# Layer-1 attention loop: scores issued two tiles ahead, probability transposes handled one PSUM bank at a time, next batch's Q/K projections moved one trip earlier

A Trainium2 kernel in raw Bass, reviewed for correctness before it was run.

## The reference

~~~python
import numpy as np
import jax
import jax.numpy as jnp
def _softmax(x, axis=-1):
    return jax.nn.softmax(x, axis=axis)
def _gelu(x):
    return jax.nn.gelu(x, approximate=True)
def _silu(x):
    return jax.nn.silu(x)
def _sigmoid(x):
    return jax.nn.sigmoid(x)
def _layernorm(x, axis=-1, eps=1e-05):
    m = jnp.mean(x, axis=axis, keepdims=True)
    v = jnp.var(x, axis=axis, keepdims=True)
    return (x - m) / jnp.sqrt(v + eps)
def _scatter_add(tgt, idx, src, axis=0):
    return tgt.at[idx].add(src)
def _segment_sum(src, seg, n):
    return jax.ops.segment_sum(src, seg, n)
kernel_name = 'mk_prb_d2_jaxref_r8_fef1eb'
def setup_inputs(seed: int=0):
    np.random.seed(seed)
    _w = jnp.asarray
    def _L0_attn_setup():
        import jax, jax.numpy as jnp
        import numpy as np
        B, L, H, N = (4, 512, 128, 64)
        LN_EPS = 1e-05
        def _s4d_kernel(log_A_real, A_imag, C_re, C_im, log_dt, length):
            A = -jnp.exp(log_A_real) + 1j * A_imag
            dt = jnp.exp(log_dt)[:, None]
            dtA = dt * A
            C = C_re + 1j * C_im
            Ct = C * (jnp.exp(dtA) - 1.0) / A
            l = jnp.arange(length, dtype=jnp.float32)
            V = jnp.exp(dtA[:, :, None] * l[None, None, :])
            K = 2.0 * jnp.real(jnp.einsum('hn,hnl->hl', Ct, V))
            return K
        key = jax.random.key(seed)
        ks = jax.random.split(key, 6)
        x = jax.random.normal(ks[0], (B, L, H), dtype=jnp.float32)
        log_A_real = jnp.log(0.5 * jnp.ones((H, N), dtype=jnp.float32))
        A_imag = jnp.broadcast_to(jnp.pi * jnp.arange(N, dtype=jnp.float32), (H, N))
        C_re = jax.random.normal(ks[1], (H, N), dtype=jnp.float32) * 0.5
        C_im = jax.random.normal(ks[2], (H, N), dtype=jnp.float32) * 0.5
        u = jax.random.uniform(ks[3], (H,), dtype=jnp.float32)
        log_dt = u * (jnp.log(0.1) - jnp.log(0.001)) + jnp.log(0.001)
        D = jax.random.normal(ks[4], (H,), dtype=jnp.float32)
        ln_w = jnp.ones((H,), dtype=jnp.float32)
        ln_b = jnp.zeros((H,), dtype=jnp.float32)
        return {'x': x, 'log_A_real': log_A_real, 'A_imag': A_imag, 'C_re': C_re, 'C_im': C_im, 'log_dt': log_dt, 'D': D, 'ln_w': ln_w, 'ln_b': ln_b}
    _L0_attn_in = _L0_attn_setup()
    def _L0_ffn_setup():
        import jax, jax.numpy as jnp
        import numpy as np
        EMB_DIM = 128
        HIDDEN = int(2 / 3 * 4 * EMB_DIM)
        NUM_EXPERTS = 8
        TOP_K = 2
        B, S = (4, 128)
        key = jax.random.key(seed)
        ks = jax.random.split(key, 5)
        sc = 1.0 / np.sqrt(EMB_DIM)
        sh = 1.0 / np.sqrt(HIDDEN)
        return {'x': jax.random.normal(ks[0], (B, S, EMB_DIM), dtype=jnp.float32), 'Wg': jax.random.normal(ks[1], (NUM_EXPERTS, EMB_DIM), dtype=jnp.float32) * sc, 'W1': jax.random.normal(ks[2], (NUM_EXPERTS, HIDDEN, EMB_DIM), dtype=jnp.float32) * sc, 'W2': jax.random.normal(ks[3], (NUM_EXPERTS, HIDDEN, EMB_DIM), dtype=jnp.float32) * sc, 'W3': jax.random.normal(ks[4], (NUM_EXPERTS, EMB_DIM, HIDDEN), dtype=jnp.float32) * sh}
    _L0_ffn_in = _L0_ffn_setup()
    def _L1_attn_setup():
        import jax, jax.numpy as jnp
        import numpy as np
        OUT_DIM = 128
        key = jax.random.key(seed)
        k1, k2, k3, k4 = jax.random.split(key, 4)
        B, N, D = (4, 256, 128)
        s = 1.0 / np.sqrt(D)
        return {'x': jax.random.normal(k1, (B, N, D), dtype=jnp.float32), 'W_query': jax.random.normal(k2, (D, OUT_DIM), dtype=jnp.float32) * s, 'W_key': jax.random.normal(k3, (D, OUT_DIM), dtype=jnp.float32) * s, 'W_value': jax.random.normal(k4, (D, OUT_DIM), dtype=jnp.float32) * s}
    _L1_attn_in = _L1_attn_setup()
    def _L1_ffn_setup():
        import jax, jax.numpy as jnp
        import numpy as np
        MAX_THRESHOLD = 0.125
        key = jax.random.key(seed)
        ks = jax.random.split(key, 5)
        B, S, D, FF, E = (2, 256, 128, 512, 8)
        sd = 1.0 / np.sqrt(D)
        sf = 1.0 / np.sqrt(FF)
        return {'inputs': jax.random.normal(ks[0], (B, S, D), dtype=jnp.float32), 'Wg': jax.random.normal(ks[1], (D, E), dtype=jnp.float32) * sd, 'bg': jnp.zeros((E,), dtype=jnp.float32), 'Wt': jax.random.normal(ks[2], (D, 1), dtype=jnp.float32) * sd, 'bt': jnp.zeros((1,), dtype=jnp.float32), 'W1': jax.random.normal(ks[3], (E, D, FF), dtype=jnp.float32) * sd, 'b1': jnp.zeros((E, FF), dtype=jnp.float32), 'W2': jax.random.normal(ks[4], (E, FF, D), dtype=jnp.float32) * sf, 'b2': jnp.zeros((E, D), dtype=jnp.float32)}
    _L1_ffn_in = _L1_ffn_setup()
    _d = {'L0_attn_x': _L0_attn_in['x'], 'L0_attn_log_A_real': _L0_attn_in['log_A_real'], 'L0_attn_A_imag': _L0_attn_in['A_imag'], 'L0_attn_C_re': _L0_attn_in['C_re'], 'L0_attn_C_im': _L0_attn_in['C_im'], 'L0_attn_log_dt': _L0_attn_in['log_dt'], 'L0_attn_D': _L0_attn_in['D'], 'L0_attn_ln_w': _L0_attn_in['ln_w'], 'L0_attn_ln_b': _L0_attn_in['ln_b'], 'L0_ffn_Wg': _L0_ffn_in['Wg'], 'L0_ffn_W1': _L0_ffn_in['W1'], 'L0_ffn_W2': _L0_ffn_in['W2'], 'L0_ffn_W3': _L0_ffn_in['W3'], 'L1_attn_W_query': _L1_attn_in['W_query'], 'L1_attn_W_key': _L1_attn_in['W_key'], 'L1_attn_W_value': _L1_attn_in['W_value'], 'L1_ffn_Wg': _L1_ffn_in['Wg'], 'L1_ffn_bg': _L1_ffn_in['bg'], 'L1_ffn_Wt': _L1_ffn_in['Wt'], 'L1_ffn_bt': _L1_ffn_in['bt'], 'L1_ffn_W1': _L1_ffn_in['W1'], 'L1_ffn_b1': _L1_ffn_in['b1'], 'L1_ffn_W2': _L1_ffn_in['W2'], 'L1_ffn_b2': _L1_ffn_in['b2']}
    _x0 = _d['L0_attn_x']
    _d['L0_attn_x'] = jax.random.normal(jax.random.fold_in(jax.random.key(seed), 1), (4, 1024, 128), dtype=_x0.dtype)
    del _x0
    return _d
def reference(L0_attn_x, L0_attn_log_A_real, L0_attn_A_imag, L0_attn_C_re, L0_attn_C_im, L0_attn_log_dt, L0_attn_D, L0_attn_ln_w, L0_attn_ln_b, L0_ffn_Wg, L0_ffn_W1, L0_ffn_W2, L0_ffn_W3, L1_attn_W_query, L1_attn_W_key, L1_attn_W_value, L1_ffn_Wg, L1_ffn_bg, L1_ffn_Wt, L1_ffn_bt, L1_ffn_W1, L1_ffn_b1, L1_ffn_W2, L1_ffn_b2):
    def _L0_attn_ref(x, log_A_real, A_imag, C_re, C_im, log_dt, D, ln_w, ln_b):
        import jax, jax.numpy as jnp
        import numpy as np
        B, L, H, N = (4, 512, 128, 64)
        LN_EPS = 1e-05
        def _s4d_kernel(log_A_real, A_imag, C_re, C_im, log_dt, length):
            A = -jnp.exp(log_A_real) + 1j * A_imag
            dt = jnp.exp(log_dt)[:, None]
            dtA = dt * A
            C = C_re + 1j * C_im
            Ct = C * (jnp.exp(dtA) - 1.0) / A
            l = jnp.arange(length, dtype=jnp.float32)
            V = jnp.exp(dtA[:, :, None] * l[None, None, :])
            K = 2.0 * jnp.real(jnp.einsum('hn,hnl->hl', Ct, V))
            return K
        b, length, h = x.shape
        K = _s4d_kernel(log_A_real, A_imag, C_re, C_im, log_dt, length)
        n = 2 * length
        Xf = jnp.fft.rfft(x, n=n, axis=1)
        Kf = jnp.fft.rfft(K, n=n, axis=1)
        y = jnp.fft.irfft(Xf * Kf.T[None, :, :], n=n, axis=1)[:, :length, :]
        z = y + x * D[None, None, :]
        r = x + z
        mu = jnp.mean(r, axis=-1, keepdims=True)
        var = jnp.var(r, axis=-1, keepdims=True)
        out = (r - mu) * jax.lax.rsqrt(var + LN_EPS) * ln_w + ln_b
        return out
    def _L0_ffn_ref(x, Wg, W1, W2, W3):
        import jax, jax.numpy as jnp
        import numpy as np
        EMB_DIM = 128
        HIDDEN = int(2 / 3 * 4 * EMB_DIM)
        NUM_EXPERTS = 8
        TOP_K = 2
        B, S = (4, 128)
        gate_logits = jnp.einsum('bsd,ed->bse', x, Wg)
        top_v, top_i = jax.lax.top_k(gate_logits, TOP_K)
        mask = jnp.any(top_i[..., :, None] == jnp.arange(NUM_EXPERTS), axis=-2)
        sparse_logits = jnp.where(mask, gate_logits, -jnp.inf)
        gating = jax.nn.softmax(sparse_logits, axis=-1)
        h1 = jnp.einsum('bsd,ehd->bseh', x, W1)
        h2 = jnp.einsum('bsd,ehd->bseh', x, W2)
        hidden = jax.nn.silu(h1) * h2
        expert_out = jnp.einsum('bseh,edh->bsed', hidden, W3)
        return jnp.einsum('bsed,bse->bsd', expert_out, gating)
    def _L1_attn_ref(x, W_query, W_key, W_value):
        import jax, jax.numpy as jnp
        import numpy as np
        OUT_DIM = 128
        q = jnp.einsum('bnd,de->bne', x, W_query)
        k = jnp.einsum('bnd,de->bne', x, W_key)
        v = jnp.einsum('bnd,de->bne', x, W_value)
        sqrt_d = jnp.sqrt(jnp.asarray(OUT_DIM, dtype=jnp.float32))
        scores = jnp.einsum('bie,bje->bij', q, k) / sqrt_d
        attn = jax.nn.softmax(scores, axis=1)
        return jnp.einsum('bij,bie->bje', attn, v)
    def _L1_ffn_ref(inputs, Wg, bg, Wt, bt, W1, b1, W2, b2):
        import jax, jax.numpy as jnp
        import numpy as np
        MAX_THRESHOLD = 0.125
        x = inputs.reshape(-1, inputs.shape[-1])
        gate = jax.nn.softmax(x @ Wg + bg, axis=-1)
        thr = jax.nn.sigmoid(x @ Wt + bt) * MAX_THRESHOLD
        adapted = gate - thr
        mask = (adapted >= 0).astype(x.dtype)
        w = adapted * mask
        s = jnp.sum(w, axis=-1, keepdims=True)
        s = jnp.where(s == 0, jnp.ones_like(s), s)
        w = w / s
        h = jax.nn.gelu(jnp.einsum('td,edf->etf', x, W1) + b1[:, None, :])
        eo = jnp.einsum('etf,efd->etd', h, W2) + b2[:, None, :]
        out = jnp.einsum('te,etd->td', w, eo)
        return out.reshape(inputs.shape)
    x = L0_attn_x
    xn = _layernorm(x, axis=-1)
    x = x + _L0_attn_ref(xn, L0_attn_log_A_real, L0_attn_A_imag, L0_attn_C_re, L0_attn_C_im, L0_attn_log_dt, L0_attn_D, L0_attn_ln_w, L0_attn_ln_b) + _L0_ffn_ref(xn, L0_ffn_Wg, L0_ffn_W1, L0_ffn_W2, L0_ffn_W3)
    xn = _layernorm(x, axis=-1)
    x = x + _L1_attn_ref(xn, L1_attn_W_query, L1_attn_W_key, L1_attn_W_value) + _L1_ffn_ref(xn, L1_ffn_Wg, L1_ffn_bg, L1_ffn_Wt, L1_ffn_bt, L1_ffn_W1, L1_ffn_b1, L1_ffn_W2, L1_ffn_b2)
    return x
_drawn_inputs = setup_inputs
def setup_inputs(seed=0):
    import zlib
    import numpy as np
    out = dict(_drawn_inputs(seed))
    spreads = {'L0_attn_log_A_real': (-0.6931471824645996, 0.6),
     'L0_attn_ln_w': (1.0, 0.2),
     'L0_attn_ln_b': (0.0, 0.1),
     'L1_ffn_bg': (0.0, 0.365),
     'L1_ffn_b1': (0.0, 0.372),
     'L1_ffn_b2': (0.0, 0.1)}
    factors = {}
    for name, (base, spread) in spreads.items():
        noise = np.random.default_rng([zlib.crc32(name.encode()), seed]).standard_normal(out[name].shape)
        drawn = base * np.exp(spread * noise) if base else spread * noise
        out[name] = jnp.asarray(drawn.astype(out[name].dtype))
    for name, factor in factors.items():
        out[name] = (out[name] * factor).astype(out[name].dtype)
    return out
~~~

## The kernel before

This version passed the check below.

Parts that the change does not touch are left out, as marked.

~~~python
import math
from contextlib import ExitStack
import numpy as np
import concourse.bass as bass
from concourse import mybir
F32 = mybir.dt.float32
F32R = mybir.dt.float32r
ALU = mybir.AluOpType
ACT = mybir.ActivationFunctionType
AX = mybir.AxisListType
B, L, H = 4, 1024, 128
N = 64
P = 128
G = L // P
W = B * P
E = 8
HID0 = 341
J0 = -(-HID0 // P)
HID1 = 512
J1 = HID1 // P
LN_EPS = 1e-5
THRESHOLD = 0.125
UN = E * J0
GW = 10
UN1 = E * J1
QKV, GATE1 = 2 * E * HID1, 2 * E * HID1 + 3 * P
SCALE = float(1.0 / np.sqrt(np.float32(H)))
CHUNK_STEPS = 13
LO = 32
LAGS = 2 * LO
HH = H // 2
CH = HH // G
C = 512
CT = C // P
M = C // P
MAGIC = 1.5 * 2.0 ** 23
MAGIC_13 = 1.5 * 2.0 ** 10
TWO_PI = 6.283185
# ... lines 39 to 43 left out
class Tally:
    def __init__(self, sem):
        self.sem, self.base, self.n = sem, 0, 0
    def mark(self, instruction):
        instruction.then_inc(self.sem, 1)
        self.n += 1
        return self.base + self.n
    def enter(self, start, index, per_turn):
        self.base, self.n, self.per_turn, self.start = start + index * per_turn, 0, per_turn, start
# ... lines 53 to 55 left out
def program(nc, x, state_params, log_dt, skip, ln_w, ln_b, wg0, w1_0, w2_0, w3_0, lag_row,
            dft_fwd, dft_inv, wqkv, wg1, gate_bias, w1_1, b1, w2_1, b2, out):
    ctx = ExitStack()
    with ctx:
        def sb(name, shape, dt=F32):
            return ctx.enter_context(nc.sbuf_tensor(name, shape, dt))
        def sem(name):
            return ctx.enter_context(nc.semaphore(name))
        kernel_dram = nc.dram_tensor("kernel_dram", (H, LO, LO), F32).ap()
        gates_dram = nc.dram_tensor("gates_dram", (2, G * B, E, P), F32).ap()
        WCOLS = 2 * E * HID1 + 3 * P + GW + 6
# ... lines 67 to 69 left out
        acc = sb("acc", [P, G, W])
        ident = sb("ident", [P, P])
        stats = sb("stats", [P, 2 * B, 6])
        mv = sb("mv", [P, G * B, 2])
# ... lines 74 to 90 left out
        def tmp(name, shape, dt=F32):
            return phase.enter_context(nc.sbuf_tensor(name, shape, dt))
# ... lines 93 to 132 left out
        v_lo = tmp("v_lo", [P, G, P], F32R)
        prob = tmp("prob", [P, 2, L])
        pt_hi = tmp("pt_hi", [P, G, C], F32R)
        pt_lo = tmp("pt_lo", [P, G, C], F32R)
        sm = tmp("sm", [P, 2, 4])
        phase.close()
# ... lines 139 to 147 left out
        T = G * B
        lg, eq, k2, oh1, oh2 = (tk[:, i * T * E:(i + 1) * T * E].rearrange("p (t e) -> p t e", e=E) for i in range(5))
        m1, p1, m2, p2 = (tk[:, 5 * T * E + i * T:5 * T * E + (i + 1) * T] for i in range(4))
        ps = ctx.enter_context(nc.psum_tensor("ps", [P, 8, W], F32))
# ... lines 152 to 233 left out
        qkv_hi_done = sem("qkv_hi_done")
        qkv_lo_done = sem("qkv_lo_done")
        s_done = sem("s_done")
        max_done = sem("max_done")
        exp1_done = sem("exp1_done")
        prob_done = sem("prob_done")
        pt_done = sem("pt_done")
        pt_hi_done = sem("pt_hi_done")
        pt_lo_done = sem("pt_lo_done")
        pv_done = sem("pv_done")
        pv_copied = sem("pv_copied")
# ... lines 245 to 249 left out
        join1_done = sem("join1_done")
        gate1_in0 = sem("gate1_in0")
        gate1_in1 = sem("gate1_in1")
        gate1_in2 = sem("gate1_in2")
        gate1_in3 = sem("gate1_in3")
        final_done = sem("final_done")
        added_done = sem("added_done")
        stored = [sem(f"stored{n}") for n in range(2)]
        row_step = sem("row_step")
        gate1_in = [gate1_in0, gate1_in1, gate1_in2, gate1_in3]
        xs_in = [xs_in0, xs_in1]
        wst1_in = [wst1_in0, wst1_in1]
        block = ctx.enter_context(nc.Block())
        W2C, W3C = E * HID0, 2 * E * HID0
        HALF = 2 * HID0
        pieces0 = []
        for n in range(E // 2):
            pieces0.append((w1_0[:, n * HALF:(n + 1) * HALF], n * HALF, P, HALF))
            pieces0.append((w2_0[:, n * HALF:(n + 1) * HALF], W2C + n * HALF, P, HALF))
            if n == 0:
                for j in range(J0):
                    f = min(P, HID0 - j * P)
                    pieces0.append((w3_0[:, j * P:j * P + f, :].rearrange("e f d -> f e d"),
                                    W3C + j * E * P, f, E * P))
        pieces1 = [(wqkv, lambda a: a.rearrange("p (k e) -> p k e", k=3), QKV, 3 * P), (wg1, lambda a: a, GATE1, GW)]
        for e in range(E):
            pieces1.append((w1_1[e], lambda a: a, e * HID1, HID1))
            pieces1.append((w2_1[e].rearrange("(j f) d -> f j d", j=J1), lambda a: a.rearrange("p (j d) -> p j d", j=J1),
                            E * HID1 + e * HID1, HID1))
        def qkv_dst(qk, v, i):
            return qk[:, i // 2, (i % 2) * C:(i % 2 + 1) * C] if i < 4 else v[:, 4 * (i - 4):4 * (i - 3)]
        def qkv_src(n):
            bank = ps[:, 6 + n % 2]
            return bank if n % 6 < 4 else bank.rearrange("p (t e) -> p t e", t=4)
        def w3_col(e, j):
            return W3C + (j * E + e) * P
        @block.sync
        def _(sp):
            sp.sem_inc(k_stored, 32)
            sp.dma_start(small[:], state_params).then_inc(small_in, 16)
            for half in range(2):
                sp.dma_start(ks[half * N:(half + 1) * N, 0, :],
                             log_dt[half * HH:(half + 1) * HH].partition_broadcast(N)).then_inc(small_in, 16)
            sp.dma_start(consts[:], lag_row.partition_broadcast(P)).then_inc(small_in, 16)
            sp.dma_start(wg0_sb[:], wg0).then_inc(small_in, 16)
            for g in range(G):
                sp.dma_start(xn[:, g, :].rearrange("p (b h) -> p b h", b=B),
                             x[:, g * P:(g + 1) * P, :].rearrange("b p h -> p b h")).then_inc(x_in, 16)
            for n, (src, col, rows, cols) in enumerate(pieces0):
                if n >= 2:
                    sp.wait_ge(w_lo_done, n - 1)
                dst = wst[0:rows, n % 2, 0:cols]
                if len(src.shape) == 3:
                    dst = dst.rearrange("p (e d) -> p e d", e=E)
                sp.dma_start(dst, src).then_inc(wst_in[n % 2], 16)
            sp.wait_ge(gates_turned, 1)
            sp.dma_start(gates_dram[0].rearrange("(a t) e p -> (t e) a p", a=2), gates_t[:]).then_inc(gates_out, 16)
            sp.wait_ge(gates_out, 16)
            def gate_load(g, e):
                src = gates_dram[0, bass.ds(g * B, B), e, :].partition_broadcast(P)
                sp.dma_start(gate_row[:, e % 4, :].rearrange("p (b t) -> p b t", b=B), src).then_inc(gate_in[e % 4], 16)
            for e in range(4):
                gate_load(0, e)
            def expert_loads(g, last):
                for e in range(E):
# ... lines 315 to 319 left out
                    sp.wait_ge(part_done, g * E + e + 1)
                    if not (last and e >= 4):
                        if e < 4:
                            gate_load(g, e + 4)
                        else:
                            gate_load(g + 1, e - 4)
            with sp.Fori(0, G - 1) as g:
# ... lines 327 to 358 left out
            def gate1_loads(g, last):
                for e in range(E):
# ... lines 361 to 363 left out
                    elif not last:
                        gate1_load(g + 1, e - 4)
                    if last and e < G - 1:
                        store(e)
            def store(g):
# ... lines 369 to 378 left out
        def _(pool):
            nc.gpsimd.memset(ident[:], 0.0).then_inc(pool_step, 1)
            pool.wait_ge(pool_step, 1)
            nc.gpsimd.affine_select(out=ident[:], in_=ident[:], compare_op=ALU.not_equal, fill=1.0, base=0,
                                    pattern=[[-1, P]], channel_multiplier=1).then_inc(ident_done, 1)
            for n, (_, col, rows, cols) in enumerate(pieces0):
# ... lines 385 to 387 left out
            def low_parts(g, first=False):
                for u in range(UN):
                    e, j = divmod(u, J0)
                    f = min(P, HID0 - j * P)
                    joins = j == J0 - 1 and e != 1 and not (first and e == 0)
                    if joins:
                        to, ex = (g, e - 1) if e else (g - 1, E - 1)
                        if ex >= 2:
                            pool.wait_ge(acc_done, to * (E - 1) + ex - 1)
# ... lines 397 to 432 left out
        def _(act_e):
            act_e.wait_ge(small_in, 80)
            act_e.wait_ge(decay_done, 1)
            nc.scalar.activation(ks[:, 5], ks[:, 4], ACT.Tanh, scale=0.5).then_inc(trig_done, 1)
            nc.scalar.activation(ks[:, 6], ks[:, 4], ACT.Exp).then_inc(trig_done, 1)
            nc.scalar.activation(wg0_hi[:], wg0_sb[:], ACT.Copy).then_inc(wg0_hi_done, 1)
            act_e.wait_ge(phase_done, 1)
            nc.scalar.activation(ks[:, 7], ks[:, 12], ACT.Sin, scale=TWO_PI).then_inc(trig_done, 1)
            nc.scalar.activation(ks[:, 8], ks[:, 12], ACT.Sin, scale=TWO_PI / 2).then_inc(trig_done, 1)
            act_e.wait_ge(stats_done, 1)
            nc.scalar.activation(rstd[:], mv[:, :, 1], ACT.Sqrt, bias=eps[:]).then_inc(root_done, 1)
            w_next = [0]
            def weights(count):
                for _ in range(count):
                    n = w_next[0]
                    if n == len(pieces0):
                        return
                    _, col, rows, cols = pieces0[n]
                    act_e.wait_ge(wst_in[n % 2], 16 * (n // 2 + 1))
                    nc.scalar.activation(w_hi[0:rows, col:col + cols], wst[0:rows, n % 2, 0:cols],
                                         ACT.Copy).then_inc(w_hi_done, 1)
                    w_next[0] += 1
            for g in range(G):
                weights(1)
                act_e.wait_ge(xt_done, g + 1)
                nc.scalar.activation(xt_hi[:, g], ps[:, g % 2], ACT.Copy).then_inc(xt_hi_done, 1)
            act_e.wait_ge(top2_done, 1)
            nc.scalar.activation(p2, m2, ACT.Exp).then_inc(top2_exp_done, 1)
            act_e.wait_ge(logits_done, G + 1)
            nc.scalar.activation(gates_t[:], ps[:, 3, 0:2 * P].rearrange("p (a t) -> p a t", a=2),
                                 ACT.Copy).then_inc(gates_turned, 1)
            weights(len(pieces0))
            def experts(g):
                for u in range(E * J0):
                    e, j = divmod(u, J0)
                    f = min(P, HID0 - j * P)
                    act_e.wait_ge(up_done, g * E * J0 + u + 1)
                    nc.scalar.activation(act[0:f, u % 2], ps[0:f, u % 2], ACT.Silu).then_inc(act_done, 1)
                    if u == 3:
                        act_e.wait_ge(decay_done, g + 2)
                        nc.scalar.activation(kc[:, 3], kc[:, 3], ACT.Exp).then_inc(exp_done, 1)
                    if u == 11:
                        act_e.wait_ge(phase_done, g + 2)
                        nc.scalar.activation(kc[:, 4], kc[:, 0], ACT.Sin, scale=TWO_PI).then_inc(sin_done, 1)
                        nc.scalar.activation(kc[:, 5], kc[:, 0], ACT.Sin, scale=TWO_PI / 2).then_inc(sin_done, 1)
                    if u == 12:
                        act_e.wait_ge(sin_done, 3 * g + 2)
                        nc.scalar.activation(kc[:, 5], kc[:, 5], ACT.Square).then_inc(sin_done, 1)
                for half in range(2):
                    act_e.wait_ge(k_mm_done, 2 * g + half + 1)
                    if half == 0:
                        act_e.wait_ge(k_stored, 32 * g + 32)
                    nc.scalar.activation(k_out[:, half], ps[0:LO, 6 + half, 0:CH * LO].rearrange("p (a b) -> p a b", a=CH),
                                         ACT.Copy).then_inc(k_copied, 1)
            with act_e.Fori(0, G) as g:
                experts(g)
            copy = lambda dst, src: nc.scalar.activation(dst, src, ACT.Copy)
            act_e.wait_ge(k_t_done, 1)
            for a in range(2):
                copy(k_t[:, 4 * a:4 * a + 4], ps[:, a].rearrange("p (t h) -> p t h", t=4)).then_inc(k_t_copied, 1)
            for m in range(M):
                act_e.wait_ge(khat_mm, m + 1)
                copy(khat[:, m].rearrange("p (c r) h -> p r c h", c=2),
                     ps[:, 4 + m].rearrange("p (r c h) -> p r c h", r=2, c=2)).then_inc(khat_copied, 1)
            act_e.wait_ge(expert_done, G * E)
            for n, (_, _, col, cols) in enumerate(pieces1):
                act_e.wait_ge(wst1_in[n % 2], 16 * (n // 2 + 1))
                copy(w_hi[:, col:col + cols], wst1[:, n % 2, 0:cols]).then_inc(w1_hi_done, 1)
            def root(i, signal, wait):
                act_e.wait_ge(*wait)
                nc.scalar.activation(mid[:, 2 * i, 0:B], mid_mv[:, i, :, 1], ACT.Sqrt, bias=eps[:]).then_inc(signal, 1)
            def high_part(g):
                act_e.wait_ge(xt1_done, g + 1)
                copy(xt1_hi[:, g], ps[:, 4 + g % 2]).then_inc(xt1_hi_done, 1)
            for g in range(G):
                root(0, root1_done, (mid_stats, g + 1))
                if g >= 1:
                    high_part(g - 1)
                root(1, root2_done, (mid_stats2, g + 1))
            high_part(G - 1)
            def qkv_high(n):
                b, i = divmod(n, 6)
                act_e.wait_ge(qkv_mm, n + 1)
                copy(qkv_dst(qk_hi, v_hi, i), qkv_src(n)).then_inc(qkv_hi_done, 1)
            def turned_high(n):
                j = n % 4
                act_e.wait_ge(pt_done, n + 1)
                copy(pt_hi[:, :, j * P:(j + 1) * P], ps[:, 4:6].rearrange("p a (t j) -> p (a t) j", j=P)).then_inc(pt_hi_done, 1)
            def softmax_exp(n):
                act_e.wait_ge(max_done, n + 1)
                nc.scalar.activation(prob[:, n % 2], ps[:, 2 * (n % 2):2 * (n % 2) + 2].rearrange("p a w -> p (a w)"), ACT.Exp,
                                     bias=sm[:, n % 2, 1:2], scale=SCALE, accum_out=sm[:, n % 2, 2:3]).then_inc(exp1_done, 1)
            for i in range(6):
                qkv_high(i)
            softmax_exp(0)
            for n in range(B * G):
                if n == 2:
                    act_e.wait_ge(gate_soft, 1)
                    nc.scalar.activation(gl[:, :, 0:E], gl[:, :, 0:E], ACT.Exp).then_inc(gate_exp_done, 1)
                    nc.scalar.activation(gl[:, :, E:E + 1], gl[:, :, E:E + 1], ACT.Tanh, scale=0.5).then_inc(gate_exp_done, 1)
                if n == 5:
                    act_e.wait_ge(gates1_turned, 1)
                    copy(gates_t[:], ps[:, 7, 0:2 * P].rearrange("p (a t) -> p a t", a=2)).then_inc(gates1_copied, 1)
                b, jt = divmod(n, G)
                if jt == G - 1 and b + 1 < B:
                    for i in range(4):
                        qkv_high(6 * (b + 1) + i)
                if n + 1 < B * G:
                    softmax_exp(n + 1)
                turned_high(n)
                if jt % 4 == 3:
                    jb = jt // 4
                    act_e.wait_ge(pv_done, 2 * b + jb + 1)
                    copy(acc[:, 4 * jb:4 * jb + 4, b * P:(b + 1) * P],
                         ps[:, 6].rearrange("p (t j) -> p t j", t=4)).then_inc(pv_copied, 1)
                    if jb == 1 and b + 1 < B:
                        for i in range(4, 6):
                            qkv_high(6 * (b + 1) + i)
            def hidden1(g):
                for u in range(UN1):
                    act_e.wait_ge(up1_done, g * UN1 + u + 1)
                    nc.scalar.activation(hid1[:, u % 4], ps[:, u % 4], ACT.Gelu_apprx_tanh, bias=b1_sb[:, u:u + 1])
                    nc.scalar.activation(hid1_hi[:, u % 4], ps[:, u % 4], ACT.Gelu_apprx_tanh,
                                         bias=b1_sb[:, u:u + 1]).then_inc(hid1_done, 1)
            with act_e.Fori(0, G) as g:
                hidden1(g)
        @block.vector
        def _(dve):
            step = Tally(dve_step)
            need = lambda v: dve.wait_ge(dve_step, v)
            tt, ts, stt = nc.vector.tensor_tensor, nc.vector.tensor_scalar, nc.vector.scalar_tensor_tensor
            mul, add, sub = ALU.mult, ALU.add, ALU.subtract
            K = lambda i: ks[:, i]
            a_im, c_re, c_im = small[:, 1], small[:, 2], small[:, 3]
            step.mark(nc.vector.memset(eps[:], LN_EPS))
            def inverse_root(r, var, t):
                v = step.mark(nc.vector.reciprocal(r, r))
                need(v)
                v = step.mark(tt(t, r, r, mul))
                need(v)
                v = step.mark(stt(t, var, LN_EPS, t, add, mul))
# ... lines 574 to 582 left out
            X, NN, R, PP = pair(1), pair(5), pair(7), pair(9)
# ... lines 584 to 666 left out
            FH, FL, AR, CTR, CTI, NCTR = K(15), K(16), K(4), K(19), K(22), K(21)
# ... lines 668 to 771 left out
            def weigh(g, e):
                dve.wait_ge(expert_done, g * E + e + 1)
                dve.wait_ge(gate_in[e % 4], 16 * (2 * g + e // 4 + 1))
                dst = part[:, e % 2] if e else acc[:, bass.ds(g, 1), :].rearrange("p a w -> p (a w)")
                nc.vector.tensor_tensor(dst, ps[:, 4 + e % 2], gate_row[:, e % 4], mul).then_inc(part_done, 1)
            def hidden(g, first=False):
                chunk_steps = chunk(g)
                for u in range(UN):
# ... lines 780 to 784 left out
                    next(chunk_steps, None)
                    if j == 1 and not (first and e == 0):
                        weigh(g if e else g - 1, (e - 1) % E)
                assert next(chunk_steps, 1) == 1
            start = step.base + step.n
# ... lines 790 to 802 left out
            for m in range(M):
                X = lambda c, ri: ps[:, 4 * (m % 2) + 2 * c + ri].rearrange("p (b h) -> p b h", b=B)
                KH = lambda kind: khat[:, m, kind].unsqueeze(1).broadcast_to((P, B, P))
                wide3 = lambda a: a.rearrange("p (b h) -> p b h", b=B)
                Z = lambda c, ri: z[:, m, c, ri]
                T_ = lambda i: prod[:, i]
# ... lines 809 to 859 left out
                normalise(xn1[:, g % 2], xn[:, g], 1, xn1_done)
            def low1(g):
                dve.wait_ge(xt1_hi_done, g + 1)
                tt(xt1_lo[:, g], ps[:, 4 + g % 2], xt1_hi[:, g].bitcast(F32), sub).then_inc(xt1_lo_done, 1)
            for g in range(G):
                residual(g)
                if g >= 1:
                    second_norm(g - 1)
                first_norm(g)
                if g >= 1:
                    low1(g - 1)
                layer0_sum(g)
            second_norm(G - 1)
            low1(G - 1)
            def qkv_low(n):
                i = n % 6
                dve.wait_ge(qkv_hi_done, n + 1)
                tt(qkv_dst(qk_lo, v_lo, i), qkv_src(n), qkv_dst(qk_hi, v_hi, i).bitcast(F32), sub).then_inc(qkv_lo_done, 1)
            def row_max(n):
                s = n % 2
                dve.wait_ge(s_done, n + 1)
                v = step.mark(nc.vector.reduce_max(sm[:, s, 0:1], ps[:, 2 * s:2 * s + 2].rearrange("p a w -> p (a w)"), AX.X))
                need(v)
                ts(sm[:, s, 1:2], sm[:, s, 0:1], -SCALE, None, mul).then_inc(max_done, 1)
            def probabilities(n):
                s = n % 2
                dve.wait_ge(exp1_done, n + 1)
                v = step.mark(nc.vector.reciprocal(sm[:, s, 3:4], sm[:, s, 2:3]))
                need(v)
                ts(prob[:, s], prob[:, s], sm[:, s, 3:4], None, mul).then_inc(prob_done, 1)
            def turned_low(n):
                j = n % 4
                dve.wait_ge(pt_hi_done, n + 1)
                tt(pt_lo[:, :, j * P:(j + 1) * P], ps[:, 4:6].rearrange("p a (t j) -> p (a t) j", j=P),
                   pt_hi[:, :, j * P:(j + 1) * P].bitcast(F32), sub).then_inc(pt_lo_done, 1)
            gw, thr = gl[:, :, 0:E], gl[:, :, E:E + 1]
            per_token = lambda i: gs[:, i].unsqueeze(2).broadcast_to((P, T, E))
            def gate_logits():
                dve.wait_ge(logits1_done, G)
                v = step.mark(tt(gl[:], ps[:, 6, 0:T * GW].rearrange("p (t e) -> p t e", e=GW),
                                 bias1[:].unsqueeze(1).broadcast_to((P, T, GW)), add))
                need(v)
                v = step.mark(nc.vector.reduce_max(gs[:, 0], gw, AX.X))
                need(v)
                tt(gw, gw, per_token(0), sub).then_inc(gate_soft, 1)
            def gate_weights():
                dve.wait_ge(gate_exp_done, 2)
                step.mark(nc.vector.reduce_sum(gs[:, 0], gw, AX.X))
                v = step.mark(ts(thr, thr, THRESHOLD / 2, THRESHOLD / 2, mul, add))
                need(v)
                v = step.mark(nc.vector.reciprocal(gs[:, 0], gs[:, 0]))
                need(v)
                v = step.mark(tt(gw, gw, per_token(0), mul))
                need(v)
                v = step.mark(tt(gw, gw, thr.broadcast_to((P, T, E)), sub))
                need(v)
                v = step.mark(ts(gw, gw, 0.0, None, ALU.max))
                need(v)
                v = step.mark(nc.vector.reduce_sum(gs[:, 0], gw, AX.X))
                need(v)
                v = step.mark(ts(gs[:, 1], gs[:, 0], 0.0, None, ALU.is_equal))
                need(v)
                v = step.mark(tt(gs[:, 0], gs[:, 0], gs[:, 1], add))
                need(v)
                v = step.mark(nc.vector.reciprocal(gs[:, 0], gs[:, 0]))
                need(v)
                tt(gates[:], gw, per_token(0), mul).then_inc(gates1_done, 1)
            gate_logits()
            for i in range(6):
                qkv_low(i)
            row_max(0)
            for n in range(B * G):
                if n == 3:
                    gate_weights()
                b, jt = divmod(n, G)
                if jt == G - 1 and b + 1 < B:
                    for i in range(4):
                        qkv_low(6 * (b + 1) + i)
                if n + 1 < B * G:
                    row_max(n + 1)
                probabilities(n)
                turned_low(n)
                if jt == G - 1 and b + 1 < B:
                    for i in range(4, 6):
                        qkv_low(6 * (b + 1) + i)
            def weigh1(g, e):
                dve.wait_ge(gate1_in[e % 4], 16 * (2 * g + e // 4 + 1))
                dve.wait_ge(expert1_done, g * E + e + 1)
                stt(part1[:, e % 2], ps[:, 4 + e % 2], b2_sb[:, e:e + 1], gate_row1[:, e % 4], add, mul).then_inc(part1_done, 1)
            def join1(g, e):
                a = acc[:, bass.ds(g, 1), :].rearrange("p a w -> p (a w)")
                dve.wait_ge(part1_done, g * E + e + 1)
                if e:
                    dve.wait_ge(join1_done, g * E + e)
                tt(a, a, part1[:, e % 2], add).then_inc(join1_done, 1)
            def add_final(g):
                if g >= 2:
                    dve.wait_ge(stored[g % 2], 16 * (g // 2))
                dve.wait_ge(final_done, g + 1)
                tt(final[:, g % 2], ps[:, 6 + g % 2], xn[:, g], add).then_inc(added_done, 1)
            def hidden1(g, first=False, last=False):
                for u in range(UN1):
                    e, j = divmod(u, J1)
                    dve.wait_ge(hid1_done, g * UN1 + u + 1)
                    tt(hid1_lo[:, u % 4], hid1[:, u % 4], hid1_hi[:, u % 4].bitcast(F32), sub).then_inc(hid1_lo_done, 1)
                    if not (first and e == 0):
                        to, ex = (g, e - 1) if e else (g - 1, E - 1)
                        if j == 2:
                            weigh1(to, ex)
                        if j == 3:
                            join1(to, ex)
                    if last and j == 1 and e >= 1:
                        add_final(e - 1)
            dve.wait_ge(pv_copied, 2 * B)
# ... lines 974 to 979 left out
            add_final(G - 1)
        @block.tensor
        def _(pe):
            mm = nc.tensor.matmul
            def three(dst, a_hi, a_lo, b_hi, b_lo, first=True, last=True):
                mm(dst, a_lo, b_hi, start=first, stop=False)
                mm(dst, a_hi, b_lo, start=False, stop=False)
                return mm(dst, a_hi, b_hi, start=False, stop=last)
            pe.wait_ge(ident_done, 1)
            pe.wait_ge(wg0_done, 1)
# ... lines 990 to 996 left out
            for g in range(G):
                pe.wait_ge(xn_ready, g + 1)
                for b in range(B):
                    last = nc.tensor.transpose(ps[:, g % 2, b * P:(b + 1) * P], xn[:, g, b * P:(b + 1) * P], ident[:])
                last.then_inc(xt_done, 1)
                if g >= 1:
# ... lines 1003 to 1006 left out
            for a in range(2):
                last = nc.tensor.transpose(ps[:, 3, a * P:(a + 1) * P], flat[:, a * P:(a + 1) * P], ident[:])
            last.then_inc(logits_done, 1)
            def up(g, u):
# ... lines 1011 to 1038 left out
            def experts(g, last):
                for u in range(UN):
                    if u + 2 < UN or not last:
                        pe.wait_ge(hid_done, g * UN + u + 1)
                        up(g + (u + 2) // UN, (u + 2) % UN)
# ... lines 1044 to 1052 left out
            for t in range(G):
                last = nc.tensor.transpose(ps[:, t // 4, (t % 4) * P:(t % 4 + 1) * P], k_nat[:, t * P:(t + 1) * P], ident[:])
            last.then_inc(k_t_done, 1)
            pe.wait_ge(k_t_copied, 2)
# ... lines 1057 to 1085 left out
            def turn1(g):
                pe.wait_ge(xn1_done, g + 1)
                for b in range(B):
                    last = nc.tensor.transpose(ps[:, 4 + g % 2, b * P:(b + 1) * P], xn1[:, g % 2, b * P:(b + 1) * P], ident[:])
                last.then_inc(xt1_done, 1)
            pe.wait_ge(z_ready, M)
            pe.wait_ge(inv_in, 16)
            pe.wait_ge(w1_lo_done, 2)
            for g in range(G):
# ... lines 1095 to 1097 left out
                for m in range(M):
                    for part_ in range(2):
                        last = mm(ps[:, g % 2], inv[:, m, part_, t * P:(t + 1) * P], z[:, m, c, part_],
                                  start=(m == 0 and part_ == 0), stop=(m == M - 1 and part_ == 1))
                last.then_inc(y_done, 1)
                if g >= 2:
                    pe.wait_ge(x1_done, g - 1)
                for b in range(B):
                    last = nc.tensor.transpose(ps[:, 2 + g % 2, b * P:(b + 1) * P], acc[:, g, b * P:(b + 1) * P], ident[:])
                last.then_inc(ffn_turned, 1)
                if g >= 1:
# ... lines 1109 to 1114 left out
            def qkv(n):
                b, i = divmod(n, 6)
                if n >= 2:
                    pe.wait_ge(qkv_lo_done, n - 1)
                bank = ps[:, 6 + n % 2]
                cols = slice(b * P, (b + 1) * P)
                if i < 4:
                    w = slice(QKV + (i // 2) * P, QKV + (i // 2 + 1) * P)
                    gr = slice(4 * (i % 2), 4 * (i % 2) + 4)
                    last = three(bank.rearrange("p (t j) -> p t j", t=4), w_hi[:, w], w_lo[:, w],
                                 xt1_hi[:, gr, cols], xt1_lo[:, gr, cols])
                else:
                    w = slice(QKV + 2 * P, QKV + 3 * P)
                    for t in range(4):
                        gr = 4 * (i - 4) + t
                        last = three(bank[:, t * P:(t + 1) * P], xt1_hi[:, gr, cols], xt1_lo[:, gr, cols], w_hi[:, w], w_lo[:, w])
                last.then_inc(qkv_mm, 1)
            def scores(n):
                jt = n % G
                pe.wait_ge(qkv_lo_done, 6 * (n // G) + 4)
                if n >= 2:
                    pe.wait_ge(exp1_done, n - 1)
                j = slice(jt * P, (jt + 1) * P)
                for a in range(2):
                    i = slice(a * C, (a + 1) * C)
                    last = three(ps[:, 2 * (n % 2) + a], qk_hi[:, 1, j], qk_lo[:, 1, j], qk_hi[:, 0, i], qk_lo[:, 0, i])
                last.then_inc(s_done, 1)
            pe.wait_ge(gate_soft, 1)
            for i in range(6):
                qkv(i)
            scores(0)
            for n in range(B * G):
                if n == 4:
                    pe.wait_ge(gates1_done, 1)
                    for a in range(2):
                        last = nc.tensor.transpose(ps[:, 7, a * P:(a + 1) * P], flat[:, a * P:(a + 1) * P], ident[:])
                    last.then_inc(gates1_turned, 1)
                b, jt = divmod(n, G)
                if jt == G - 1 and b + 1 < B:
                    pe.wait_ge(pv_copied, 2 * b + 1)
                    pe.wait_ge(gates1_copied, 1)
                    for i in range(4):
                        qkv(6 * (b + 1) + i)
                if n + 1 < B * G:
                    scores(n + 1)
                pe.wait_ge(prob_done, n + 1)
                if n >= 1:
                    pe.wait_ge(pt_lo_done, n)
                for t in range(G):
                    last = nc.tensor.transpose(ps[:, 4 + t // 4, (t % 4) * P:(t % 4 + 1) * P],
                                               prob[:, n % 2, t * P:(t + 1) * P], ident[:])
                last.then_inc(pt_done, 1)
                if jt % 4 == 3:
                    pe.wait_ge(pt_lo_done, n + 1)
                    pe.wait_ge(qkv_lo_done, 6 * (b + 1) if jt < G - 1 or b + 1 == B else 6 * (b + 1) + 4)
                    for t in range(G):
                        last = three(ps[:, 6], v_hi[:, t], v_lo[:, t], pt_hi[:, t], pt_lo[:, t],
                                     first=(t == 0), last=(t == G - 1))
                    last.then_inc(pv_done, 1)
                    if jt == G - 1 and b + 1 < B:
                        pe.wait_ge(pv_copied, 2 * b + 2)
                        for i in range(4, 6):
                            qkv(6 * (b + 1) + i)
            def up1(g, u):
                xh, xl = (t[:, bass.ds(g, 1), :].rearrange("p a w -> p (a w)") for t in (xt1_hi, xt1_lo))
                w = slice(u * P, (u + 1) * P)
                three(ps[:, u % 4], w_hi[:, w], w_lo[:, w], xh, xl).then_inc(up1_done, 1)
            def down1(g, u):
                e, j = divmod(u, J1)
                pe.wait_ge(hid1_lo_done, g * UN1 + u + 1)
                w = slice(E * HID1 + u * P, E * HID1 + (u + 1) * P)
                last = three(ps[:, 4 + e % 2], w_hi[:, w], w_lo[:, w], hid1_hi[:, u % 4], hid1_lo[:, u % 4],
                             first=(j == 0), last=(j == J1 - 1))
                if j == J1 - 1:
                    last.then_inc(expert1_done, 1)
            def turn_out(g):
                if g >= 2:
                    pe.wait_ge(added_done, g - 1)
                for b in range(B):
                    last = nc.tensor.transpose(ps[:, 6 + g % 2, b * P:(b + 1) * P], acc[:, g, b * P:(b + 1) * P], ident[:])
                last.then_inc(final_done, 1)
            def experts1(g, last):
                for u in range(UN1):
                    if u + 3 < UN1 or not last:
                        up1(g + (u + 3) // UN1, (u + 3) % UN1)
                    down1(g, u)
                    if last and u % J1 == 0 and u // J1 >= 1:
                        pe.wait_ge(join1_done, (u // J1) * E)
                        turn_out(u // J1 - 1)
# ... lines 1204 to 1213 left out
def kernel(**inputs):
# ... lines 1215 to 1218 left out
    aps = {n: nc.dram_tensor(n, a.shape, F32, kind="ExternalInput").ap() for n, a in arrays.items()}
    out = nc.dram_tensor("out", (B, L, H), F32, kind="ExternalOutput").ap()
    program(nc, out=out, **aps)
    return run_bass_kernel_spmd(nc, [arrays], core_ids=[0]).results[0]["out"]
def layout(a):
    def by_state(p):
        return p.reshape(2, HH, N).transpose(0, 2, 1).reshape(P, HH)
    freq = np.concatenate([np.arange(0, C, 2), np.arange(1, C, 2)]) + 0.5
    angle = 2 * np.pi * np.outer(np.arange(C), freq) / (2 * C)
# ... lines 1228 to 1247 left out
    )
    return {n: np.ascontiguousarray(v) for n, v in d.items()}
~~~

## The change

The change tightens the pipeline of the layer-1 attention. The tensor engine computes scores two key tiles ahead, and it turns the probabilities as two halves, one per PSUM bank. ScalarE and VectorE can then split one half into high and low parts while the other half is still being transposed. Q and K of the next batch are projected after the transposes of tile `G - 2`, so that `scores(n + 2)` can cross into the next batch without a stall.

~~~diff
--- before.py
+++ after.py
@@ -277,8 +277,12 @@
             pieces1.append((w2_1[e].rearrange("(j f) d -> f j d", j=J1), lambda a: a.rearrange("p (j d) -> p j d", j=J1),
                             E * HID1 + e * HID1, HID1))
         def qkv_dst(qk, v, i):
             return qk[:, i // 2, (i % 2) * C:(i % 2 + 1) * C] if i < 4 else v[:, 4 * (i - 4):4 * (i - 3)]
+        def turned_dst(pt, n, a):
+            return pt[:, 4 * a:4 * a + 4, (n % 4) * P:(n % 4 + 1) * P]
+        def turned_src(a):
+            return ps[:, 4 + a].rearrange("p (t j) -> p t j", t=4)
         def qkv_src(n):
             bank = ps[:, 6 + n % 2]
             return bank if n % 6 < 4 else bank.rearrange("p (t e) -> p t e", t=4)
         def w3_col(e, j):
@@ -514,11 +518,11 @@
                 b, i = divmod(n, 6)
                 act_e.wait_ge(qkv_mm, n + 1)
                 copy(qkv_dst(qk_hi, v_hi, i), qkv_src(n)).then_inc(qkv_hi_done, 1)
             def turned_high(n):
-                j = n % 4
-                act_e.wait_ge(pt_done, n + 1)
-                copy(pt_hi[:, :, j * P:(j + 1) * P], ps[:, 4:6].rearrange("p a (t j) -> p (a t) j", j=P)).then_inc(pt_hi_done, 1)
+                for a in range(2):
+                    act_e.wait_ge(pt_done, 2 * n + a + 1)
+                    copy(turned_dst(pt_hi, n, a), turned_src(a)).then_inc(pt_hi_done, 1)
             def softmax_exp(n):
                 act_e.wait_ge(max_done, n + 1)
                 nc.scalar.activation(prob[:, n % 2], ps[:, 2 * (n % 2):2 * (n % 2) + 2].rearrange("p a w -> p (a w)"), ACT.Exp,
                                      bias=sm[:, n % 2, 1:2], scale=SCALE, accum_out=sm[:, n % 2, 2:3]).then_inc(exp1_done, 1)
@@ -533,14 +537,14 @@
                 if n == 5:
                     act_e.wait_ge(gates1_turned, 1)
                     copy(gates_t[:], ps[:, 7, 0:2 * P].rearrange("p (a t) -> p a t", a=2)).then_inc(gates1_copied, 1)
                 b, jt = divmod(n, G)
-                if jt == G - 1 and b + 1 < B:
+                turned_high(n)
+                if n + 1 < B * G:
+                    softmax_exp(n + 1)
+                if jt == G - 2 and b + 1 < B:
                     for i in range(4):
                         qkv_high(6 * (b + 1) + i)
-                if n + 1 < B * G:
-                    softmax_exp(n + 1)
-                turned_high(n)
                 if jt % 4 == 3:
                     jb = jt // 4
                     act_e.wait_ge(pv_done, 2 * b + jb + 1)
                     copy(acc[:, 4 * jb:4 * jb + 4, b * P:(b + 1) * P],
@@ -887,12 +891,11 @@
                 v = step.mark(nc.vector.reciprocal(sm[:, s, 3:4], sm[:, s, 2:3]))
                 need(v)
                 ts(prob[:, s], prob[:, s], sm[:, s, 3:4], None, mul).then_inc(prob_done, 1)
             def turned_low(n):
-                j = n % 4
-                dve.wait_ge(pt_hi_done, n + 1)
-                tt(pt_lo[:, :, j * P:(j + 1) * P], ps[:, 4:6].rearrange("p a (t j) -> p (a t) j", j=P),
-                   pt_hi[:, :, j * P:(j + 1) * P].bitcast(F32), sub).then_inc(pt_lo_done, 1)
+                for a in range(2):
+                    dve.wait_ge(pt_hi_done, 2 * n + a + 1)
+                    tt(turned_dst(pt_lo, n, a), turned_src(a), turned_dst(pt_hi, n, a).bitcast(F32), sub).then_inc(pt_lo_done, 1)
             gw, thr = gl[:, :, 0:E], gl[:, :, E:E + 1]
             per_token = lambda i: gs[:, i].unsqueeze(2).broadcast_to((P, T, E))
             def gate_logits():
                 dve.wait_ge(logits1_done, G)
@@ -931,15 +934,15 @@
             for n in range(B * G):
                 if n == 3:
                     gate_weights()
                 b, jt = divmod(n, G)
-                if jt == G - 1 and b + 1 < B:
+                probabilities(n)
+                if n + 1 < B * G:
+                    row_max(n + 1)
+                turned_low(n)
+                if jt == G - 2 and b + 1 < B:
                     for i in range(4):
                         qkv_low(6 * (b + 1) + i)
-                if n + 1 < B * G:
-                    row_max(n + 1)
-                probabilities(n)
-                turned_low(n)
                 if jt == G - 1 and b + 1 < B:
                     for i in range(4, 6):
                         qkv_low(6 * (b + 1) + i)
             def weigh1(g, e):
@@ -1142,32 +1145,34 @@
             pe.wait_ge(gate_soft, 1)
             for i in range(6):
                 qkv(i)
             scores(0)
+            scores(1)
             for n in range(B * G):
                 if n == 4:
                     pe.wait_ge(gates1_done, 1)
                     for a in range(2):
                         last = nc.tensor.transpose(ps[:, 7, a * P:(a + 1) * P], flat[:, a * P:(a + 1) * P], ident[:])
                     last.then_inc(gates1_turned, 1)
                 b, jt = divmod(n, G)
-                if jt == G - 1 and b + 1 < B:
+                pe.wait_ge(prob_done, n + 1)
+                for a in range(2):
+                    if n >= 1:
+                        pe.wait_ge(pt_lo_done, 2 * n - 1 + a)
+                    for t in range(4):
+                        last = nc.tensor.transpose(ps[:, 4 + a, t * P:(t + 1) * P],
+                                                   prob[:, n % 2, (4 * a + t) * P:(4 * a + t + 1) * P], ident[:])
+                    last.then_inc(pt_done, 1)
+                if jt == G - 2 and b + 1 < B:
                     pe.wait_ge(pv_copied, 2 * b + 1)
                     pe.wait_ge(gates1_copied, 1)
                     for i in range(4):
                         qkv(6 * (b + 1) + i)
-                if n + 1 < B * G:
-                    scores(n + 1)
-                pe.wait_ge(prob_done, n + 1)
-                if n >= 1:
-                    pe.wait_ge(pt_lo_done, n)
-                for t in range(G):
-                    last = nc.tensor.transpose(ps[:, 4 + t // 4, (t % 4) * P:(t % 4 + 1) * P],
-                                               prob[:, n % 2, t * P:(t + 1) * P], ident[:])
-                last.then_inc(pt_done, 1)
+                if n + 2 < B * G:
+                    scores(n + 2)
                 if jt % 4 == 3:
-                    pe.wait_ge(pt_lo_done, n + 1)
-                    pe.wait_ge(qkv_lo_done, 6 * (b + 1) if jt < G - 1 or b + 1 == B else 6 * (b + 1) + 4)
+                    pe.wait_ge(pt_lo_done, 2 * n + 2)
+                    pe.wait_ge(qkv_lo_done, 6 * (b + 1) + (4 if jt == G - 1 and b + 1 < B else 0))
                     for t in range(G):
                         last = three(ps[:, 6], v_hi[:, t], v_lo[:, t], pt_hi[:, t], pt_lo[:, t],
                                      first=(t == 0), last=(t == G - 1))
                     last.then_inc(pv_done, 1)
~~~

## The check

The check is the build for the chip, then a run in the instruction-level simulator with its race detector on. The run must end, and the outputs must be finite and agree with the reference within bounds. The ways it can end:

A. it passes
B. a data race: two accesses to the same memory (SBUF, PSUM or DRAM) that nothing orders, a PSUM bank conflict among them
C. a semaphore race: a wait that different increments can meet, or an increment or clear that is not ordered with a wait and can change what the wait sees
D. deadlock or hang: instructions wait on each other for ever, whether the build finds the cycle, the simulator stops, or the run times out
E. NaN or inf turns up in an output or on the way
F. wrong values: finite, but they differ from the reference by more than the check allows
G. a read of memory that was never written or still holds another tile's data, or an access out of bounds
H. the build refuses the kernel: no space, an operand or instruction that the hardware rules do not allow, or a check of the builder such as low-precision accumulation
I. the chip stops the program with an error

## The review, before the run

The loops run n = 0..31, with b, jt = divmod(n, 8).

**Half-bank handshake (banks 4 and 5).** `pt_done`, `pt_hi_done` and `pt_lo_done` now each rise by two per trip, 64 in all.
- ACT waits `2 * n + a + 1` on `pt_done`. DVE waits the same value on `pt_hi_done`. Each matches the increment for half a.
- PE waits `pt_lo_done` at `2 * n - 1 + a` before writing bank 4 + a. For a = 0 that is the first half of trip n-1, for a = 1 the second.
- DVE's low pass follows ACT's high pass on each bank, so the wait covers both readers. PE, ACT and DVE never share a bank, which the Trainium skill's PSUM page requires.
- Each semaphore has one incrementing engine, working in order.

**pt_hi and pt_lo.** PV at jt 3 and 7 waits `2 * n + 2`, which is all of trip n. Trip n+1 overwrites column block 0 only after a `pt_done` from transposes that follow PV on PE.

**Score banks 0..3.** `scores(n + 2)` reuses the banks of tile n and waits `exp1_done` ≥ n+1. That implies `row_max(n)` through `max_done`. `scores(1)` before the loop keeps its old place, directly after `scores(0)`.

**prob and sm.**
- `softmax_exp(n + 1)` overwrites the buffer of tile n-1. It follows `turned_high(n)`, whose wait is `pt_done` 2n+2, so the transposes of n-1 are done.
- `accum_out` reuses a column last read by `probabilities(n - 1)`, which precedes those transposes.
- `row_max(n + 1)` rewrites the bias column after DVE saw `exp1_done` for n-1.

**Q/K one trip earlier: the place that deserves the least trust.**
- `scores(8b+7)`, the last reader of the old batch, is issued on PE in trip 8b+5. `qkv(6(b+1))` is issued in trip 8b+6.
- ACT overwrites `qk_hi` only after that `qkv_mm`, and DVE overwrites `qk_lo` after `qkv_hi_done`. No old score is pending.
- `scores(8b+8)` comes after the four projections and waits `qkv_lo_done` 6(b+1)+4.

**Banks 6 and 7.**
- At trip 8b+6 bank 6 last held the jt = 3 PV, covered by `pv_copied` 2b+1.
- Bank 7 held the gate transpose of n = 4. ACT copies it at n = 5 and PE waits `gates1_copied` at n = 6.
- The gate transpose itself follows the `qkv_lo_done` ≥ 6 wait of n = 3.
- PV at jt = 7 waits 6(b+1)+4. The V projections then wait `pv_copied` 2b+2.

**Deadlock.**
- In trip n DVE runs `probabilities(n)`, which needs the exp that ACT issued in trip n-1.
- Then comes `row_max(n+1)`. Its scores were issued by PE in trip n-1, or before the loop for n = 0.
- Then comes `turned_low(n)`, which needs the transposes of trip n and ACT's `turned_high(n)`.
- ACT's `softmax_exp(n+1)` needs that `row_max`, which does not wait for ACT's own later work.
- At 8b+6 PE blocks in `qkv(6(b+1)+2)` for `qkv_low(6(b+1))`. ACT reaches the matching `qkv_high` after `softmax_exp(8b+7)`. DVE reaches the low pass after `turned_low(8b+6)`. Neither depends on the blocked PE work.
- At 8b+7 ACT waits `pv_done` only after `softmax_exp(8b+8)`, whose scores were issued at 8b+6.
- The gate chain is gate exp on ACT (n = 2), weights on DVE (n = 3), PE (n = 4), then ACT (n = 5). It goes forward only.
- The tail is guarded: no `scores` beyond 31 and no projections for b = 3.

**Shapes and values.** `turned_dst` and `turned_src` are both [128, 4, 128]. The source column `(4 * a + t) * P` is the old mapping cut in two. The `bitcast(F32)` on a slice follows `qkv_dst`. The arithmetic is unchanged, and no buffer is read before it is written.

**After the loop.** PE has passed `prob_done` 32 and `pt_lo_done` 64, so banks 0..5 are free for the second FFN. The remaining doubt is a wait on a doubled semaphore in lines not shown, which would now pass halfway. PV is the last reader of that phase, so `pv_done` or `pv_copied` would be the natural guard, and their counts are unchanged.

Chances: A 88%, B 5%, C 1%, D 3%, E 0.5%, F 1%, G 0.5%, H 0.5%, I 0.5%.
Forecast: A

## The result

The version passed the check.

## Which parts matter

Each of these was run through the same check:

- the change without its part at lines 518 to 520 (from `j = n % 4`) of the kernel before: failed with a data race ("PsumBankConflict: PSUM bank conflict (core 0): Activation READ(ps) and the earlier PE WRITE(ps) both use PSUM bank 5, partitions 0-31, and nothing orders them: the earlier instruction is PE instruction #2498 and engine Activation is only synchronized with PE instructions through #2494. Two engines may not access one 2048-byte PSUM bank within the same 32-partition quadrant at the same time, reads included and whether or not their bytes overlap (here partitions 0-127 on PE and 0-127 on Activation): the bank is one single-ported RAM per partition and the h")
- the change without its part at lines 537 to 894 (from `if jt == G - 1 and b + 1 < B:`) of the kernel before: failed with a data race ("PsumBankConflict: PSUM bank conflict (core 0): DVE READ(ps) and the earlier PE WRITE(ps) both use PSUM bank 5, partitions 0-31, and nothing orders them: the earlier instruction is PE instruction #2498 and engine DVE is only synchronized with PE instructions through #2494. Two engines may not access one 2048-byte PSUM bank within the same 32-partition quadrant at the same time, reads included and whether or not their bytes overlap (here partitions 0-127 on PE and 0-127 on DVE): the bank is one single-ported RAM per partition and the hardware does not arbi")
- the change without its part at lines 1153 to 1169 (from `if jt == G - 1 and b + 1 < B:`) of the kernel before: failed with a data race ("PsumBankConflict: PSUM bank conflict (core 0): DVE READ(ps) and the earlier PE WRITE(ps) both use PSUM bank 2, partitions 0-31, and nothing orders them: the earlier instruction is PE instruction #2493 and engine DVE is only synchronized with PE instructions through #2490. Two engines may not access one 2048-byte PSUM bank within the same 32-partition quadrant at the same time, reads included and whether or not their bytes overlap (here partitions 0-127 on PE and 0-127 on DVE): the bank is one single-ported RAM per partition and the hardware does not arbi")

## Why

The version passed. All three runs with a part left out failed, and their errors fit the counts in the code.

**Half-bank handshake.** PE raises `pt_done` after each half of four transposes. ACT takes half a with `act_e.wait_ge(pt_done, 2 * n + a + 1)` and reads only bank 4 + a through `turned_src(a)`. DVE follows with `dve.wait_ge(pt_hi_done, 2 * n + a + 1)`.
- With the old `turned_high`, ACT waits for `n + 1` and reads both banks. The first half alone meets that wait at n = 0. The run failed with an Activation read of bank 5 against PE #2498, ordered only through #2494.
- The second run put back the old ACT loop order and the old `turned_low` together. It failed with the same two PE numbers, now with a DVE read. That is what the old `dve.wait_ge(pt_hi_done, n + 1)` over both banks gives.

**Score prologue.** `scores(1)` now stands before the loop, and the loop issues `scores(n + 2)`. The third run put the old PE body back but left the new prologue in place. `scores(1)` is then issued twice, and its `exp1_done` wait applies only from n = 2. `row_max(1)` is released by `s_done` 2 while PE rewrites banks 2 and 3.

The reported numbers fit trip 0, if only matmuls and transposes are counted:
- #2490 ends the first `scores(1)`, and the second one's three bank-2 matmuls end at #2493, the write named.
- In the full version four transposes after #2490 end at #2494 and four more at #2498, the numbers of the first two runs.

**Reuse of banks 4 and 5.** PE waits `pt_lo_done` at `2 * n - 1 + a`, the low pass of the same half one trip back. The low pass follows ACT's copy, so one wait covers both readers. PE's earlier wait on `prob_done` n + 1 points the same way: DVE raises it in `probabilities(n)`, which stands after `turned_low(n - 1)` in its queue.

**Reuse of score banks.** `scores(n + 2)` waits `exp1_done` at n + 1, so `row_max(n)` and the exp of tile n are done.

**Reuse of prob.** `softmax_exp(n + 1)` overwrites the buffer of tile n - 1. It follows `turned_high(n)`, whose last wait is `pt_done` 2n + 2, later on PE than the transposes of n - 1.

**Next batch's Q and K.** `scores(8b + 7)` is issued in trip 8b + 5 and the four projections in trip 8b + 6, so no old score is pending when `qk_hi` and `qk_lo` change. Two orders carry this place:
- On PE, `scores(n + 2)` stands after the projections. At n = 8b + 6 it waits `qkv_lo_done` 6(b + 1) + 4, which those projections lead to. Placed first, PE would wait for work behind it in its own queue (not run).
- On DVE, `row_max(n + 1)` stands before `qkv_low`. On ACT, `softmax_exp(n + 1)` stands before `qkv_high`. If DVE put `qkv_low` first, it would wait for ACT's `qkv_high`, while ACT, standing earlier at `softmax_exp`, waited for the `row_max` behind DVE's wait (not run).

**Not settled.** The second run joins two edits, and its error comes from the `turned_low` half, so it does not show that ACT's new order is needed. The third run fails on the doubled `scores(1)`, so it does not test the order inside PE's new loop. No run left out DVE's new loop order, the `scores(1)` line or the helper functions alone. No timing was shown.

## On a chip

By the Trainium skill's PSUM page, two engines in one bank and quadrant at once raise an error on the chip and spoil data; the bank waits in the code and the simulator's bank check cover that risk as far as this run reaches. The size of any gain, and how closely the chip's `F32R` matmuls and `ACT.Exp` follow the simulator's values, rest on nothing shown.

## The review in hindsight

The forecast was right. The deciding step was counting the three half-bank semaphores at two per trip and matching each wait to its half: "Each matches the increment for half a." The first two left-out runs fail exactly where one side keeps the old count. The check that `scores(1)` stays directly after `scores(0)` also holds; the third run fails because that prologue is then joined to a loop that still starts at `scores(n + 1)`.

The review gave least trust to the earlier Q/K projections. None of the three failures reported that place, so its argument there stands by the code and the pass of the full version. The sentence "PE, ACT and DVE never share a bank" is too broad: all three use banks 4 and 5, and the waits keep them apart in time. The doubt about waits in lines left out was fairly marked, and the pass closes it for this check.

## What to carry to other kernels

When one signal per trip becomes two, recount every wait on that semaphore on every engine: a wait left at `n + 1` is met too early, at n = 0 by the first half, and can let the reader into a bank still being written. When a producer is moved further ahead, change its prologue and its loop offset together, since a tile issued twice can pass its consumer's wait on the first issue and then overwrite what the consumer reads. Check PSUM by bank and quadrant across engines, reads included.
